# A change to a kernel

A Trainium2 kernel in raw Bass. Each change is traced through the code before it is run; then its result is given, and at the end why.

## The inputs

The reference program's inputs, by name, type and shape:

~~~text
x: float32 [8, 256, 128]
cond_64: float32 [8, 64]
mask_BxS_bf1: bool [8, 256]
L0_cond_g_norm: float32 [128]
L0_cond_Wq: float32 [128, 1024]
L0_cond_Wkv: float32 [128, 128]
L0_cond_q_scale: float32 [64]
L0_cond_k_scale: float32 [64]
L0_cond_null_attn_bias: float32 [16]
L0_cond_w0: float32 [1, 128]
L0_cond_b0: float32 [128]
L0_cond_g0: float32 [128]
L0_cond_w1: float32 [128, 128]
L0_cond_b1: float32 [128]
L0_cond_g1: float32 [128]
L0_cond_w2: float32 [128, 16]
L0_cond_b2: float32 [16]
L0_cond_Wout: float32 [1024, 128]
L0_cond_g_out: float32 [128]
L0_ffn_clip_x: float32 [1]
L0_ffn_clip_down: float32 [1]
L0_ffn_w_gate: float32 [352, 128]
L0_ffn_w_up: float32 [352, 128]
L0_ffn_w_down: float32 [128, 352]
~~~

## The kernel

This version passes the check below. Parts that the changes do not touch are left out, as marked.

~~~python
from contextlib import ExitStack
import concourse.bass as bass
from concourse import mybir
F32 = mybir.dt.float32
F32R = mybir.dt.float32r
BF16 = mybir.dt.bfloat16
I8 = mybir.dt.int8
I32 = mybir.dt.int32
U8 = mybir.dt.uint8
U16 = mybir.dt.uint16
ALU = mybir.AluOpType
ACT = mybir.ActivationFunctionType
AX = mybir.AxisListType
P = 128
B, N, C = 8, 256, 128
H, D = 16, 64
HP = H // 2
I = 352
# ... lines 19 to 25 left out
KEYS1 = N + 2
KEYS0 = P + 1
KEYS = 2 * KEYS1
BW = N + 2
TABW = N + P - 1
GB = 4
GH = H // GB
class Group:
    def __init__(self, at):
        self.at = at
# ... lines 36 to 47 left out
        self.kT = self.next if self.g == 1 + late else None
# ... lines 49 to 51 left out
def heads(at):
    b, h = at // GB, at % GB * GH
    return [(b * H + h + i, b % 2, h + i) for i in range(GH)]
# ... lines 55 to 59 left out
    for at in range(LOOP):
        group(Group(at))
def build(nc, x, cond, mask, g_norm, Wq, Wkv, q_scale, k_scale, null_bias, w0, b0, g0, w1, b1, g1, w2, b2,
          Wout, g_out, clip_x, clip_down, w_gate, w_up, w_down, out):
    table_dram = nc.dram_tensor("relative_table", [H, TABW], F32, kind="Internal")
    with ExitStack() as ctx:
# ... lines 66 to 69 left out
        prob = sb("prob", [P, 2, H, KEYS])
        early = prob[:, 1, :, :].rearrange("p h k -> p (h k)")
        wq = early[:, 0:H * D]
        xT0 = early[:, H * D + 4 * C:H * D + 4 * C + N]
        hid, hidn = (early[:, at:at + 2 * C].rearrange("p (t c) -> p t c", t=2) for at in (H * D, H * D + 2 * C))
        late = prob[:, 0, :, :].rearrange("p h k -> p (h k)")
        wrow = late[:, 0:3 * IT * P].rearrange("p (k t c) -> p k t c", k=3, t=IT)
        ident = sb("ident", [P, P])
        identb = sb("identb", [P, P], BF16)
        neghalf = sb("neghalf", [P, 16])
        X = sb("X", [P, 2 * B, C])
        gcol = sb("gcol", [P, 1])
        wqh = sb("wqh", [P, H * D], F32R)
        wql = sb("wql", [P, H * D], F32R)
# ... lines 84 to 91 left out
        vnull = sb("vnull", [P, HP, 2 * H])
        unull = sb("unull", [P, 2, C])
        sel = sb("sel", [P, 2])
        nb = sb("nb", [P, H])
        mask_u = sb("mask_u", [1, B * N], U8)
        mask_min = sb("mask_min", [1, 1], I32)
        mrow = sb("mrow", [1, B, KEYS1 + KEYS0], BF16)
        ones_row = sb("ones_row", [1, P], BF16)
        bias = sb("bias", [P, H, BW])
        w0b, b0b, g0b, b1b, g1b = (sb(n, [P, C]) for n in ("w0b", "b0b", "g0b", "b1b", "g1b"))
        w1s = sb("w1s", [P, C])
        w2s = sb("w2s", [P, H])
        b2c = sb("b2c", [H, 1])
        pos_i = sb("pos_i", [P, 2], I32)
        pos = sb("pos", [P, 2])
        hidT = sb("hidT", [P, N])
        table = sb("table", [H, TABW])
# ... lines 109 to 124 left out
        xTh = [sb(f"xTh{i}", [P, N], F32R) for i in range(2)]
        xTl = [sb(f"xTl{i}", [P, N], F32R) for i in range(2)]
        xTr = sb("xTr", [P, N])
# ... lines 128 to 133 left out
        kT = [sb(f"kT{i}", [P, KEYS1]) for i in range(2)]
# ... lines 135 to 138 left out
        qT = [sb(f"qT{i}", [P, HP, N]) for i in range(2)]
        score = sb("score", [P, 4, KEYS])
        negmax = sb("negmax", [P, 2, H, 2])
        rowsum = sb("rowsum", [P, 2, H, 2])
        rrow = sb("rrow", [P, 2, H, 2])
        pT = sb("pT", [P, 4, 3 * P])
        pTe = sb("pTe", [P, 4, 3 * P])
        oT = sb("oT", [P, 2, HP, N])
        pnT = sb("pnT", [P, P])
# ... lines 148 to 151 left out
        yT = sb("yT", [P, B * N])
# ... lines 153 to 159 left out
        words = B * N // 4
# ... lines 161 to 166 left out
        table_load = sb("table_load", [P, 3])
        sgu = sb("sgu", [P, 2, IT])
        spare = prob[:, :, :, :].rearrange("p a h k -> p (a h k)")
        hT = spare[:, 0:IT * B * N].rearrange("p (f n) -> p f n", f=IT)
        res = spare[:, IT * B * N:(IT + 1) * B * N].rearrange("p (t c) -> p t c", c=C)
        hmax = sb("hmax", [P, 4 * IT])
        last_gate, last_up = (spare[:, IT * B * N + 1024 * a:IT * B * N + 1024 * (a + 1)]
# ... lines 174 to 177 left out
        front, back = psum("front", 2), psum("back", 2)
        bank = [two[:, i, :] for two in (front, back) for i in range(2)]
        bank += [psum(f"bank{i}", 1)[:, 0, :] for i in range(4, 8)]
        score_ps = bank[0:4]
        val_ps, q_ps, qT_ps, misc = bank[4:8]
        front_tails, back_tails = front[:, :, 3 * P:4 * P], back[:, :, 3 * P:4 * P]
        def halves(ps):
            return ps[:, 0:N].rearrange("p (t c) -> p t c", t=2)
        def y_turned(m):
            return front_tails if m < B - 2 else halves(qT_ps)
        def null_out(m):
            return (bank[3][:, 3 * P:4 * P] if m < B - 1 else qT_ps[:, 0:P])[0:2 * H, :]
        def y_out(t):
# ... lines 191 to 197 stand in the diff
        table_pad, table_out, stored = sem("table_pad"), sem("table_out"), sem("stored")
        ld_v, sel_ready, min_ready = sem("ld_v"), sem("sel_ready"), sem("min_ready")
        ld_bias = [sem(f"ld_bias{k}") for k in range(4)]
        consts = sem("consts")
        iota_done = sem("iota_done")
        wkv_ready, wq_ready, qks_ready = sem("wkv_ready"), sem("wq_ready"), sem("qks_ready")
        mask_ready = sem("mask_ready")
        mlp_v, mlp_stat, mlp_a, mlp_t, mlp_p = (sem(n) for n in ("mlp_v", "mlp_stat", "mlp_a", "mlp_t", "mlp_p"))
        null_v, null_a = sem("null_v"), sem("null_a")
        null_column, null_zero = sem("null_column"), sem("null_zero")
        w_v, w_t, w_a = sem("w_v"), sem("w_t"), sem("w_a")
        ffn_w = sem("ffn_w")
        x_stat, x_aggr, x_eps, x_rstd, x_norm = (sem(n) for n in ("x_stat", "x_aggr", "x_eps", "x_rstd", "x_norm"))
# ... lines 211 to 214 left out
        wq_high, wq_low, ld_w1 = sem("wq_high"), sem("wq_low"), sem("ld_w1")
        k_n2, k_clamp, k_rk, kz_ready, kT_done, kT_ready = (sem(n) for n in (
            "k_n2", "k_clamp", "k_rk", "kz_ready", "kT_done", "kT_ready"))
        q_done, q_sq, q_n2, q_clamp, q_rq, q_norm, qT_done, qT_ready = (sem(n) for n in (
            "q_done", "q_sq", "q_n2", "q_clamp", "q_rq", "q_norm", "qT_done", "qT_ready"))
# ... lines 220 to 234 left out
        x8, h8, last_ready, last_done, scaled, v_ready = (sem(n) for n in (
            "x8", "h8", "last_ready", "last_done", "scaled", "v_ready"))
        x_dram = x.rearrange("b (t p) c -> p (b t) c", p=P)
        out_dram = out.rearrange("b (t p) c -> p (b t) c", p=P)
        def row(v):
            return v.partition_broadcast(P)
        def col(v):
            return v.rearrange("(p a) -> p a", a=1)
        block = ctx.enter_context(nc.Block())
        @block.sync
        def _(sp):
            sp.dma_start(X[:, 0:2, :], x_dram[:, 0:2, :]).then_inc(ld_x0, 16)
            for dst, src in ((gcol[:, :], col(g_norm)), (wkv[:, :], Wkv)):
# ... lines 248 to 255 stand in the diff
            sp.dma_start(X[:, 2:, :], x_dram[:, 2:, :]).then_inc(ld_x, 16)
            sp.dma_start(wout[:, :, :], Wout.rearrange("(k p) c -> p k c", p=P)).then_inc(ld_wout, 16)
            sp.wait_ge(mlp_v, 8)
            sp.wait_ge(table_pad, 1)
            sp.dma_start(table_dram.ap(), table[:, :]).then_inc(table_out, 16)
            sp.wait_ge(table_out, 16)
            for k in range(4):
                for blk in range(2):
                    toeplitz = bass.AP(table_dram, 4 * k * TABW + blk * P, [[1, P], [TABW, 4], [1, P]])
                    sp.dma_start(bias[:, 4 * k:4 * k + 4, blk * (P + 1) + 1:(blk + 1) * (P + 1)], toeplitz)\
                      .then_inc(ld_bias[k], 16)
            for dst, src in ((gout[:, :], col(g_out)),
                             (clips[:, 0:1], row(clip_x)), (clips[:, 1:2], row(clip_down))):
                sp.dma_start(dst, src).then_inc(ld_misc, 16)
            sp.wait_ge(w_pad, 2)
            for dst, src in ((wrow[:, 0, 0:IT - 1, :], w_gate[0:(IT - 1) * P, :].rearrange("(t p) c -> p t c", p=P)),
# ... lines 272 to 275 left out
                sp.dma_start(dst, src).then_inc(ld_ffn, 16)
            for k in range(4):
                if k < 3:
                    sp.wait_ge(res_ready[k], 1)
                else:
                    sp.wait_ge(res_last, 1)
                sp.dma_start(out_dram[:, 4 * k:4 * k + 4, :], res[:, 4 * k:4 * k + 4, :]).then_inc(stored, 16)
            sp.wait_ge(stored, 16 * 4)
        @block.gpsimd
        def _(pool):
            pool.memset(ident[:, :], 0.0).then_inc(consts, 1)
            pool.memset(neghalf[:, :], -0.5).then_inc(consts, 1)
            pool.iota(pos_i[:, :], pattern=[[P, 2]], base=0, channel_multiplier=1).then_inc(iota_done, 1)
            pool.wait_ge(consts, 2)
            pool.affine_select(out=ident[:, :], in_=ident[:, :], compare_op=ALU.not_equal, fill=1.0, base=0,
# ... lines 291 to 296 stand in the diff
                    pool.tensor_scalar(src, src, EPS, 1.0, ALU.add, ALU.mult).then_inc(clamped, 1)
                else:
                    pool.tensor_scalar(src, src, 1e-24, None, ALU.max).then_inc(clamped, 1)
                pool.wait_ge(clamped, n + 1)
                pool.tensor_tensor(dst, src, neghalf[:, 0:width], ALU.pow).then_inc(done, 1)
            def x_power(n):
                power(mv[:, :, 1], rstd[:, :], n, 2, lambda: held(pool, x_aggr, 2 * (n + 1), pool_passed),
                      x_eps, x_rstd, True)
            def k_power(n):
                power(kn2[:, 0:2], rk[:, 0:2], n, 2, lambda: held(pool, k_n2, 2 * (n + 1), pool_passed),
                      k_clamp, k_rk, False)
            def q_power(c, q):
                power(qn2[:, q, :], rq[:, q, :], c, 8, lambda: held(pool, q_n2, c + 1, pool_passed),
                      q_clamp, q_rq, False)
            def y_power(m):
                power(omv[:, :, 1], ors[:, :], m, 2, lambda: held(pool, y_aggr, 2 * (m + 1), pool_passed),
                      y_eps, y_rstd, True)
            def mlp_power(layer):
                pool.wait_ge(mlp_v, 3 + 3 * layer)
# ... lines 316 to 325 stand in the diff
            for q in range(2):
                q_power(q, q)
            pool.wait_ge(ld_null, 16)
            pool.tensor_copy(bias[:, :, 0:1], nb[:, :].unsqueeze(2)).then_inc(null_column, 1)
            q_power(2, 2)
            x_power(1)
            q_power(3, 3)
            pool.wait_ge(wq_high, 1)
            pool.tensor_tensor(wql[:, :], wq[:, :], wqh[:, :].bitcast(F32), ALU.subtract).then_inc(wq_low, 1)
            def normalise(pair):
                held(pool, inverted, pair[0][0] // 2 + 1, pool_passed)
                for _, par, h in pair:
                    for t, cols in ((1, slice(0, KEYS1)), (0, slice(KEYS1, KEYS1 + KEYS0))):
                        pool.tensor_scalar(prob[:, par, h, cols], prob[:, par, h, cols], rrow[:, par, h, t:t + 1],
                                           1.0, ALU.mult, ALU.mult).then_inc(normed, 1)
            def group(s):
                if s.kT is not None:
                    k_power(s.kT)
# ... lines 344 to 364 left out
                y_power(B - 1)
            over_groups(group)
            ending()
            pool.wait_ge(f_v, 2)
            pool.tensor_scalar(sgu[:, :, :], wsc[:, 0:2, :], asc[:, 0:1], 1.0, ALU.mult, ALU.mult).then_inc(sgu_ready, 1)
            for k in range(4):
                pool.wait_ge(last_ready, 2 * (k + 1))
                pool.tensor_tensor(hT[:, IT - 1, 512 * k:512 * k + 512], last_gate[:, k % 2, :], last_up[:, k % 2, :],
                                   ALU.mult).then_inc(last_done, 1)
            pool.wait_ge(scaled, 2)
            pool.tensor_tensor(res[:, 4:8, :], res[:, 4:8, :], X[:, 4:8, :], ALU.add).then_inc(res_ready[1], 1)
        @block.scalar
        def _(act):
# ... lines 378 to 383 stand in the diff
                act.dma_start(dst, src).then_inc(ld_v, 16)
            def xT_evac(n, ps):
                act.wait_ge(xT_done, n + 1)
                if n > 1:
                    act.wait_ge(xT_low, n - 1)
                act.copy(halves(xTh[n % 2]), ps).then_inc(xT_ready, 1)
                act.copy(halves(xTr), ps[:, ::-1, ::-1]).then_inc(xT_ready, 1)
            def kv_evac(n, ps):
                act.wait_ge(kv_done, n + 1)
                act.copy(kv[:, :, :], ps).then_inc(kv_ready, 1)
            def v_copy(n):
                if n > 1:
                    act.wait_ge(o_done, GB * (n - 1))
                act.wait_ge(kv_ready, n + 1)
                act.copy(val[n % 2][:, :, :], kv[:, :, D:2 * D]).then_inc(v_ready, 1)
            def kT_evac(n, ps):
                act.wait_ge(kT_done, n + 1)
                act.copy(kT[n % 2][:, :].rearrange("p (b k) -> p b k", b=2)[:, :, 1:P + 1], ps).then_inc(kT_ready, 1)
            def yT_evac(m):
# ... lines 403 to 405 left out
                act.activation(halves(yT[:, m * N:m * N + N]), y_turned(m), ACT.Copy,
                               scale=gout[:, 0:1]).then_inc(yT_ready, 1)
            def q_square(c, ps):
                act.wait_ge(q_done, c + 1)
                act.wait_ge(q_n2, c) if c > 0 else None
                act.activation(sq[:, :, :], ps[:, :].rearrange("p (h d) -> p h d", d=D), ACT.Square).then_inc(q_sq, 1)
            def mlp_silu(layer):
                act.wait_ge(mlp_v, 4 + 3 * layer)
                act.wait_ge(mlp_p, 2 * layer + 2)
                for t in range(2):
                    last = act.activation(hid[:, t, :], hidn[:, t, :], ACT.Silu, scale=mrs[:, t:t + 1])
                last.then_inc(mlp_a, 1)
            def mlp_turned(layer):
                act.wait_ge(mlp_t, 2 * layer + 1)
                act.copy(hidT[:, :], bank[0][:, 0:N]).then_inc(mlp_a, 1)
            act.wait_ge(consts, 2)
            act.activation(table_load[:, 0:1], neghalf[:, 0:1], ACT.Silu)
            mlp_silu(0)
            act.wait_ge(xT_done, 1)
# ... lines 425 to 450 stand in the diff
                for t in range(2):
                    dst = vnull[a * D:a * D + D, :, :].rearrange("p k h -> p (k h)")[:, 2 * a + t::2 * H + 4]
                    act.copy(dst, vcol[a * D:a * D + D, 0:1].broadcast_to([D, HP])).then_inc(vnull_ready, 1)
            def exponent(head):
                g, par, h = head
                for t, cols in ((1, slice(0, KEYS1)), (0, slice(KEYS1, KEYS1 + KEYS0))):
                    act.wait_ge(scored, 2 * g + (1 if t else 2))
                    act.activation(prob[:, par, h, cols], score[:, h % 4, cols], ACT.Exp, scale=-1.0,
                                   bias=negmax[:, par, h, t:t + 1],
                                   accum_out=rowsum[:, par, h, t:t + 1]).then_inc(exped, 1)
            def pT_evac(at, i):
                g, _, h = heads(at)[i]
                act.wait_ge(pT_done, g + 1)
                if at > 0:
                    act.wait_ge(o_done, at - 1 if at == LOOP + 1 else at)
                act.copy(pT[:, h % 4, :], bank[i][:, 0:3 * P]).then_inc(pT_ready, 1)
            def null_evac(m):
                act.wait_ge(n_done, m + 1)
                act.copy(pnT[0:2 * H, :], null_out(m)).then_inc(n_ready, 1)
            def wT_evac(k):
                act.wait_ge(w_t, k + 1)
                act.copy(wT[:, k, :, :], score_ps[k % 2][:, 0:IT * P].rearrange("p (t c) -> p t c", t=IT))\
                   .then_inc(w_a, 1)
            def group(s):
                if s.quarter is not None and s.quarter >= 4:
                    q_square(s.quarter, q_ps)
# ... lines 477 to 479 left out
                if s.g == 2 and s.next is not None:
                    v_copy(s.next)
                exponent(heads(s.at)[0])
                if s.at == 0:
                    xT_evac(1, halves(misc))
# ... lines 485 to 488 left out
                if s.kv is not None:
                    kv_evac(s.kv, front_tails)
# ... lines 491 to 495 left out
                if s.kT is not None:
                    kT_evac(s.kT, front_tails)
# ... lines 498 to 501 left out
                if s.first and s.g == 1:
                    act.wait_ge(unull_done, 1)
                    act.wait_ge(null_zero, 2)
                    act.wait_ge(sel_ready, 1)
                    for t in range(2):
                        act.activation(unull[0:2 * H, t, :], misc[0:2 * H, 0:C], ACT.Copy,
                                       scale=sel[0:2 * H, t:t + 1]).then_inc(unull_ready, 1)
                if s.first and s.g == 3:
                    act.wait_ge(ld_misc, 16 * 3)
                    act.activation(sig[:, :], clips[:, :], ACT.Exp, scale=-1.0).then_inc(sig_exp, 1)
            def ending():
# ... lines 513 to 531 left out
                act.copy(sdrow[:, :], score_ps[1][:, 0:C]).then_inc(w_a, 1)
# ... lines 533 to 535 left out
            act.activation(table_load[:, 2:3], neghalf[:, 0:1], ACT.Silu)
            for k in range(4):
                for f in range(IT):
# ... lines 539 to 547 left out
                    else:
                        if k > 1:
                            act.wait_ge(last_done, k - 1)
                        if k < 2:
                            cols = slice(512 * (k + 2), 512 * (k + 2) + 512)
                            act.wait_ge(x8, k + 3)
                            act.copy(xqb[:, cols], xq[:, cols]).then_inc(xq_ready, 1)
# ... lines 555 to 558 left out
            for k in range(4):
                for f in range(IT):
                    act.wait_ge(h8, k * IT + f + 1)
                    act.copy(hqb[:, f, 512 * k:512 * k + 512], hq[:, f, 512 * k:512 * k + 512]).then_inc(hq_ready, 1)
        @block.tensor
        def _(pe):
            def xT_make(n, t, ps):
                if t == 0:
                    pe.wait_ge(x_norm, 2 * (n + 1))
                product = pe.transpose(ps[:, t, :], xn[:, t, :], ident[:, :])
# ... lines 569 to 576 left out
            def kT_make(n, t, ps):
                if t == 0:
                    pe.wait_ge(kz_ready, n + 1)
                product = pe.transpose(ps[:, t, :], kz[:, t, :], ident[:, :])
                if t == 1:
                    product.then_inc(kT_done, 1)
            def yT_make(m, t):
                if t == 0:
                    pe.wait_ge(y_norm, 2 * (m + 1))
                    if m >= B - 2:
                        pe.wait_ge(qT_ready, GB * B)
                product = pe.transpose(y_turned(m)[:, t, :], yn[:, t, :], ident[:, :])
                if t == 1:
                    product.then_inc(yT_done, 1)
            def q_make(c, q, par, ps):
                pe.wait_ge(q_norm, c)
                for xx, ww in ((xTh, wqh), (xTh, wql), (xTl, wqh)):
                    last = pe.matmul(ps[:, :], xx[par][:, P * (q % 2):P * (q % 2) + P],
                                     ww[:, 512 * (q // 2):512 * (q // 2) + 512], start=xx is xTh and ww is wqh,
# ... lines 596 to 601 stand in the diff
                pe.wait_ge(q_norm, c + 1)
                if c > 0:
                    pe.wait_ge(qT_ready, c)
                for k in range(4):
# ... lines 606 to 621 stand in the diff
            pe.wait_ge(ld_w1, 16)
            for t in range(2):
                last = pe.matmul(bank[1][:, t * P:t * P + P], hidT[:, t * P:t * P + P], w1s[:, :], start=True, stop=True)
            last.then_inc(mlp_t, 1)
            pe.wait_ge(wkv_ready, 1)
            for t in range(2):
                kv_make(0, t, halves(misc))
# ... lines 629 to 649 stand in the diff
            def w_turn(k):
                if k == 0:
                    pe.wait_ge(ident_b, 1)
                    pe.wait_ge(scored, 2 * B * H)
                pe.wait_ge(w_v, 3 + k)
                if k > 1:
                    pe.wait_ge(w_a, k - 1)
                for t in range(IT):
                    last = pe.matmul(score_ps[k % 2][:, t * P:t * P + P], wintb[:, k, t, :], identb[:, :],
                                     start=True, stop=True)
                last.then_inc(w_t, 1)
            def down_scale_turn():
                pe.wait_ge(w_a, 2)
                pe.wait_ge(w_v, 6)
                pe.matmul(score_ps[1][:, 0:C], wrow[:, 2, 0, :], ident[:, :], start=True, stop=True).then_inc(w_t, 1)
            def null_output():
# ... lines 666 to 668 left out
                for k in range(HP):
                    last = pe.matmul(misc[0:2 * H, 0:C], vnull[:, k, :], wout[:, k, :], start=k == 0,
                                     stop=k == HP - 1)
                last.then_inc(unull_done, 1)
            def null_weights(m):
                pe.transpose(null_out(m), prob[:, m % 2, :, :].rearrange("p h k -> p (h k)")[:, ::KEYS1],
                             ident[:, :]).then_inc(n_done, 1)
# ... lines 676 to 683 left out
                            pe.wait_ge(y_norm, 2 * m)
                k = 2 * g + pair
                for t in range(2):
                    pe.matmul(y_out(t), oT[:, m % 2, k, t * P:t * P + P], wout[:, k, :], start=k + t == 0,
                              stop=False, skip_group_check=True)
            def y_null(m):
                pe.wait_ge(n_ready, m + 1)
                for t in range(2):
                    pe.matmul(y_out(t), pnT[:, :], unull[:, t, :], start=False, stop=True,
                              skip_group_check=True).then_inc(y_done, 1)
            def scores(s, pair, masked):
                g, par, h = heads(s.at)[2 * pair]
                banks = score_ps[2 * pair:2 * pair + 2]
# ... lines 697 to 703 stand in the diff
                                  start=True, stop=True)
                for t, at, c0 in ((1, 0, 0), (0, KEYS1, P + 1)):
                    for a in range(2):
                        rows = slice(a * D, a * D + D)
                        product = pe.matmul(banks[a][:, at:at + KEYS1 - c0],
                                            qT[par][rows, h // 2, t * P:t * P + P], kT[par][rows, c0:KEYS1],
                                            start=not masked, stop=True, skip_group_check=True)
                        if t == 0:
                            product.then_inc(s_done, 1)
            def values(at):
                m, g = at // GB, at % GB
                if at == LOOP:
                    pe.wait_ge(pTe_ready, GH)
# ... lines 717 to 725 left out
                for pair in range(2):
                    for blk, c0, c1, i0 in ((1, 0, N, 0), (0, N, N + P, P)):
                        for a in range(2):
                            last = pe.matmul(ps[a * D:a * D + D, pair * N + i0:pair * N + N], val[m % 2][:, blk, :],
                                             turned[:, 2 * pair + a, c0:c1], start=blk == 1, stop=blk == 0,
                                             skip_group_check=True)
                last.then_inc(o_done, 1)
            def low_make(s, t):
                if s.kv is not None:
                    kv_make(s.kv, t, front_tails)
                if s.kT is not None:
                    kT_make(s.kT, t, front_tails)
# ... lines 738 to 741 left out
            def low_out(s):
                if s.kv is not None:
                    pe.wait_ge(kv_ready, s.kv + 1)
                if s.kT is not None:
                    pe.wait_ge(kT_ready, s.kT + 1)
# ... lines 747 to 750 left out
            def turn(s, i):
                g, par, h = heads(s.turned)[i]
# ... lines 753 to 756 left out
                if g == H * B - 1:
# ... lines 758 to 764 left out
                for k, c0 in enumerate((KEYS1 + 1, P + 2, 1)):
                    product = pe.transpose(bank[i][:, k * P:k * P + P], prob[:, par, h, c0:c0 + P], ident[:, :])
# ... lines 767 to 781 left out
            def ending(masked):
# ... lines 783 to 813 left out
                        y_products(at, pair)
                y_null(s.null)
                for k in range(3):
                    w_turn(k)
                down_scale_turn()
                keep_busy(8, q_ps)
            def group(s, masked):
                if s.at == 2:
                    first_scores(s, masked)
                    values(s.summed)
                    second_scores(s, masked)
                else:
                    if s.summed is not None:
                        values(s.summed)
                    first_scores(s, masked)
                    if s.at == 0:
                        keep_busy(6, bank[5])
                    second_scores(s, masked)
                if s.at == 0:
                    for t in range(2):
                        xT_make(1, t, halves(misc))
                if s.at == 1:
                    null_output()
                if s.summed is not None:
                    y_products(s.summed, 0)
                    y_products(s.summed, 1)
                if s.g == 1 and s.prev is not None:
                    y_null(s.prev)
                if s.turned is not None:
                    turn(s, 0)
                    turn(s, 1)
                if s.quarter is not None:
                    qT_make(s.quarter)
# ... lines 847 to 855 left out
            def over_partitions(k):
                pe.wait_ge(f_v, 1 + 3 * k)
                pe.transpose(misc[:, 0:P], amax[:, k:k + 1].broadcast_to([P, P]), ident[:, :]).then_inc(spread, 1)
            def ffn():
                for t in range(2):
                    yT_make(B - 1, t)
                keep_busy(8, q_ps)
                over_partitions(0)
                keep_busy(12, q_ps)
# ... lines 865 to 877 left out
                for k in range(3):
# ... lines 879 to 881 left out
                    for j in range(4):
                        i0 = (4 * k + j) * P
                        for f in range(IT):
                            last = pe.matmul(down_ps[k % 2][:, j * P:j * P + P], hqb[:, f, i0:i0 + P], wT[:, 2, f, :],
                                             start=f == 0, stop=f == IT - 1)
                    last.then_inc(down_done, 1)
# ... lines 888 to 895 left out
            with pe.If(least == ALL_KEYS):
# ... lines 897 to 905 left out
        def _(dve):
            def x_stats(n):
                for t in range(2):
                    dve.bn_stats(stat[:, t, :], X[:, 2 * n + t, :]).then_inc(x_stat, 1)
# ... lines 910 to 912 left out
            def x_normalise(n):
                dve.wait_ge(x_rstd, n + 1)
                dve.wait_ge(x_aggr, 2 * (n + 1))
                for t in range(2):
                    dve.tensor_scalar(xn[:, t, :], X[:, 2 * n + t, :], mv[:, t, 0:1], rstd[:, t:t + 1],
                                      ALU.subtract, ALU.mult).then_inc(x_norm, 1)
            def xT_split_low(n, par):
                dve.wait_ge(xT_ready, 2 * (n + 1))
                dve.tensor_tensor(xTl[par][:, :], xTr[:, ::-1], xTh[par][:, :].bitcast(F32),
                                  ALU.subtract).then_inc(xT_low, 1)
            def k_norm2(n):
                dve.wait_ge(kv_ready, n + 1)
                for t in range(2):
                    dve.tensor_tensor_reduce(ksq[:, t, :], kv[:, t, 0:D], kv[:, t, 0:D], 1.0, 0.0,
                                             ALU.mult, ALU.add, kn2[:, t:t + 1]).then_inc(k_n2, 1)
            def k_scale_out(src, t):
                dst = kz[:, t, :].rearrange("p (a r) -> p a r", r=D)
                return dve.scalar_tensor_tensor(dst, src.unsqueeze(1).broadcast_to([P, 2, D]), rk[:, t:t + 1],
                                                qks[:, :].unsqueeze(1).broadcast_to([P, 2, D]), ALU.mult, ALU.mult)
            def k_normalise(n):
                dve.wait_ge(k_rk, n + 1)
                for t in range(2):
                    last = k_scale_out(kv[:, t, 0:D], t)
                last.then_inc(kz_ready, 1)
            def q_norm2(c, q):
                dve.wait_ge(q_sq, c + 1)
                dve.tensor_reduce(qn2[:, q, :], sq[:, :, :], AX.X, ALU.add).then_inc(q_n2, 1)
            def q_normalise(c, q, ps):
                dve.wait_ge(q_rq, c + 1)
                if c > 0:
                    dve.wait_ge(qT_done, c)
                dve.tensor_tensor(qn[:, :, :], ps[:, :].rearrange("p (h d) -> p h d", d=D),
                                  rq[:, q, :].unsqueeze(2).broadcast_to([P, 8, D]), ALU.mult).then_inc(q_norm, 1)
            def qT_evac(c, q, par):
                dve.wait_ge(qT_done, c + 1)
                dve.tensor_copy(qT[par][:, 4 * (q // 2):4 * (q // 2) + 4, P * (q % 2):P * (q % 2) + P],
                                qT_ps[:, :].rearrange("p (k i) -> p k i", k=4)).then_inc(qT_ready, 1)
            def mlp_centre(k, g):
                dve.wait_ge(mlp_v, k)
                for t in range(2):
                    last = dve.bn_stats(mst[:, t, :], hid[:, t, :])
                last.then_inc(mlp_stat, 1)
                dve.wait_ge(mlp_stat, k // 3 + (k % 3) // 2)
                for t in range(2):
                    last = dve.bn_aggr(mmv[:, t, :], mst[:, t, :])
                last.then_inc(mlp_v, 1)
                dve.wait_ge(mlp_v, k + 1)
                for t in range(2):
                    last = dve.scalar_tensor_tensor(hidn[:, t, :], hid[:, t, :], mmv[:, t, 0:1], g[:, :],
                                                    ALU.subtract, ALU.mult)
                last.then_inc(mlp_v, 1)
            dve.wait_ge(iota_done, 1)
            dve.tensor_copy(pos[:, :], pos_i[:, :]).then_inc(mlp_v, 1)
            dve.wait_ge(ld_x0, 16)
            x_stats(0)
            dve.wait_ge(mlp_v, 1)
            dve.wait_ge(ld_mlp0, 16 * 3)
            for t in range(2):
                last = dve.scalar_tensor_tensor(hid[:, t, :], w0b[:, :], pos[:, t:t + 1], b0b[:, :], ALU.mult, ALU.add)
            last.then_inc(mlp_v, 1)
            mlp_centre(2, g0b)
            x_normalise(0)
            dve.wait_ge(ld_kv, 16 * 2)
            dve.tensor_scalar(wkv[:, :], wkv[:, :], gcol[:, 0:1], None, ALU.mult).then_inc(wkv_ready, 1)
# ... lines 977 to 983 stand in the diff
            dve.memset(ones_row[0:1, :], 1.0).then_inc(mask_ready, 1)
            dve.wait_ge(consts, 3)
            dve.tensor_reduce(sel[:, ::-1], ident[:, 0:2 * H].rearrange("p (h t) -> p t h", t=2), AX.X,
                              ALU.add).then_inc(sel_ready, 1)
            dve.wait_ge(mlp_t, 2)
            dve.wait_ge(ld_mlp, 16 * 2)
# ... lines 990 to 1010 stand in the diff
            dve.wait_ge(ld_x, 16)
# ... lines 1012 to 1019 stand in the diff
                    dve.wait_ge(ld_ffn, 16 * 5)
                    dve.tensor_reduce(wmax[:, 0:2, :], wrow[:, 0:2, :, :], AX.X, ALU.max,
                                      apply_absolute_value=True).then_inc(w_v, 1)
                if h == 1:
                    dve.tensor_reduce(wmax[:, 2, 0:1], wrow[:, 2, :, :].rearrange("p t c -> p (t c)"), AX.X, ALU.max,
                                      apply_absolute_value=True).then_inc(w_v, 1)
                    dve.wait_ge(w_v, 2)
                    dve.tensor_copy(wmax[:, 2, 1:IT], wmax[:, 2, 0:1].broadcast_to([P, IT - 1])).then_inc(ffn_w, 1)
                    dve.wait_ge(ffn_w, 1)
                    dve.tensor_scalar(wsc[:, :, :], wmax[:, :, :], 1.0 / QMAX, 1e-30, ALU.mult,
                                      ALU.max).then_inc(ffn_w, 1)
                    dve.wait_ge(ffn_w, 2)
# ... lines 1032 to 1048 left out
            def score_pair(pair):
                for g, par, h in pair:
                    held(dve, s_done, g + 1, dve_passed)
                    ps = score_ps[h % 4]
                    for t, c0, w in ((1, 0, KEYS1), (0, KEYS1, KEYS0)):
                        dve.tensor_tensor_reduce(score[:, h % 4, c0:c0 + w], ps[:, c0:c0 + w], bias[:, h, 0:w],
                                                 -1.0, -3.0 * NEG, ALU.add, ALU.min,
                                                 negmax[:, par, h, t:t + 1]).then_inc(scored, 1)
            def invert(pair):
                g, par, h = pair[0]
                dve.wait_ge(exped, 2 * g + 4)
                dve.reciprocal(rrow[:, par, h:h + 2, :], rowsum[:, par, h:h + 2, :]).then_inc(inverted, 1)
# ... lines 1061 to 1072 left out
            def yT_absmax(m):
                dve.wait_ge(yT_ready, m + 1)
                dve.tensor_reduce(ymax[:, m:m + 1], yT[:, m * N:m * N + N], AX.X, ALU.max,
                                  apply_absolute_value=True).then_inc(y_max, 1)
            def clip_scales():
                dve.wait_ge(sig_exp, 1)
                dve.tensor_scalar(sig[:, :], sig[:, :], 1.0, None, ALU.add).then_inc(sig_ready, 1)
                dve.wait_ge(sig_ready, 1)
                dve.reciprocal(sig[:, :], sig[:, :]).then_inc(sig_ready, 1)
            def last_normalise():
                _, par, h = heads(GB * B - 1)[3]
                dve.wait_ge(inverted, 2 * GB * B)
                for t, cols in ((1, slice(0, KEYS1)), (0, slice(KEYS1, KEYS1 + KEYS0))):
                    dve.tensor_scalar(prob[:, par, h, cols], prob[:, par, h, cols], rrow[:, par, h, t:t + 1],
                                      None, ALU.mult).then_inc(last_normed, 1)
            def group(s):
                if s.quarter >= 4:
                    q_norm2(s.quarter, s.quarter % 4)
                if s.summed is not None:
                    oT_copy(s.summed)
                if s.g == 2 and s.prev is not None:
                    y_normalise(s.prev)
                if s.first:
                    dve.wait_ge(ld_bias[s.g], 16 * 2)
                score_pair(heads(s.at)[0:2])
                if s.turned is not None:
                    invert(heads(s.turned)[2:4])
                if s.kT is not None:
# ... lines 1101 to 1108 stand in the diff
                if s.quarter > 2:
                    qT_evac(s.quarter, s.quarter % 4, s.quarter // 4 % 2)
                if s.at == 1:
                    xT_split_low(1, 1)
                    x_stats(2)
                if s.at == 2:
                    x_normalise(2)
                if s.at == GB:
                    xT_split_low(2, 0)
                if s.kv is not None:
                    k_norm2(s.kv)
                if s.g == 0 and s.prev is not None and s.b + 2 < B:
                    x_normalise(s.b + 2)
# ... lines 1122 to 1129 left out
            def pTe_copy(i):
                dve.wait_ge(pT_done, heads(LOOP)[i][0] + 1)
                dve.tensor_copy(pTe[:, i, :], bank[i][:, 0:3 * P]).then_inc(pTe_ready, 1)
# ... lines 1133 to 1165 left out
            dve.tensor_reduce(yraw[:, :], qT_ps[:, 0:N], AX.X, ALU.max, apply_absolute_value=True).then_inc(raw_max, 1)
# ... lines 1167 to 1169 left out
            def scales(k):
                dve.wait_ge(sig_ready, 2)
                dve.wait_ge(spread, k + 1)
                dve.tensor_reduce(gmax[:, k:k + 1], misc[:, 0:P], AX.X, ALU.max).then_inc(g_max, 1)
# ... lines 1174 to 1179 left out
            def h_absmax(k, f):
# ... lines 1181 to 1184 left out
                dve.tensor_reduce(hmax[:, k * IT + f:k * IT + f + 1], hT[:, f, 512 * k:512 * k + 512], AX.X, ALU.max,
                                  apply_absolute_value=True).then_inc(hmax_ready, 1)
            dve.wait_ge(y_max, B)
            dve.tensor_reduce(amax[:, 0:1], ymax[:, :], AX.X, ALU.max, apply_absolute_value=True).then_inc(f_v, 1)
# ... lines 1189 to 1211 left out
            dve.tensor_reduce(amax[:, 1:2], hmax[:, :], AX.X, ALU.max).then_inc(f_v, 1)
# ... lines 1213 to 1217 left out
            def down_scale(k):
# ... lines 1219 to 1221 left out
                if k != 1:
                    dve.wait_ge(scaled, k + 1)
                    dve.tensor_tensor(res[:, 4 * k:4 * k + 4, :], res[:, 4 * k:4 * k + 4, :], X[:, 4 * k:4 * k + 4, :],
                                      ALU.add).then_inc(res_ready[k], 1)
# ... lines 1226 to 1238 left out
            dve.tensor_tensor(res[:, 12:16, :], res[:, 12:16, :], X[:, 12:16, :], ALU.add).then_inc(res_last, 1)
# ... lines 1240 to 1243 left out
_OUTS = [((B, N, C), 'float32')]
# ... lines 1245 to 1262 left out
~~~

## The check

Each version is built for the chip and then run in the instruction-level simulator with its race detector on. The run must end, and the outputs must be finite and agree with the reference within bounds. A version can fail by a data race, a semaphore race, a deadlock, NaN or inf, wrong values, a read of memory that it has not written, or a refusal by the build. The simulator fills memory that was never written with NaN and refuses most reads of bytes that still belong to an earlier tile. The race detector takes semaphore waits and drains, with what follows from them, as order. Queue order serves between TensorE's matmuls and transposes, except in the row-tile case below; on another engine it does not order a compute instruction's write after an earlier compute instruction's read, whatever the distance. It also counts as data races, when nothing orders them, two engines on one PSUM bank and 32-partition quadrant, reads included; two matmuls from different row tiles of one tiling mode into one bank and quadrant; and two Pool instructions in which different Q7 cores both read or both write the same 16 partitions, the cores being counted from each operand's start partition. A wait on an engine's compute instruction covers its earlier compute instructions. Most reads of SBUF or PSUM bytes last written under another tensor's name are refused, padding included.

## Change 1, to the kernel above

~~~diff
--- before.py
+++ after.py
@@ -191,7 +191,7 @@
             return misc[:, t * P:t * P + P]
         gate_ps, up_ps, down_ps = bank[0:3], bank[3:6], bank[6:8]
         last_down_ps = bank[2:6]
-        q_ps0 = [bank[i] for i in (5, 2, 3, 4)]
+        q_ps0 = [bank[i] for i in (5, 2, 4, 5)]
         ld_x0, ld_x, ld_kv, ld_wq, ld_keys, ld_mlp0, ld_mlp, ld_w2, ld_mask, ld_null, ld_misc, ld_wout, ld_ffn = (
             sem(n) for n in ("ld_x0", "ld_x", "ld_kv", "ld_wq", "ld_keys", "ld_mlp0", "ld_mlp", "ld_w2", "ld_mask",
                              "ld_null", "ld_misc", "ld_wout", "ld_ffn"))
@@ -248,8 +248,6 @@
                 sp.dma_start(dst, src).then_inc(ld_kv, 16)
             sp.dma_start(wq[:, :], Wq).then_inc(ld_wq, 16)
             sp.dma_start(mask_u[:, :], mask.rearrange("(a b) n -> a (b n)", a=1)).then_inc(ld_mask, 16)
-            for dst, src in ((b1b[:, :], row(b1)), (g1b[:, :], row(g1))):
-                sp.dma_start(dst, src).then_inc(ld_mlp, 16)
             for dst, src in ((w2s[:, :], w2), (b2c[:, :], col(b2))):
                 sp.dma_start(dst, src).then_inc(ld_w2, 16)
             sp.dma_start(nb[:, :], row(null_bias)).then_inc(ld_null, 16)
@@ -291,6 +289,10 @@
                                pattern=[[-1, P]], channel_multiplier=1).then_inc(consts, 1)
             pool.memset(bias[:, :, P + 1:P + 2], NEG).then_inc(consts, 1)
             pool.memset(table[:, 0:P - 1], NEG).then_inc(table_pad, 1)
+            pool.memset(mrow[:, :, 0:KEYS1 + 1:P + 1], 0.0).then_inc(consts, 1)
+            pool.memset(vnull[:, :, :], 0.0).then_inc(consts, 1)
+            pool.memset(unull[:, :, :], 0.0).then_inc(null_zero, 1)
+            pool.memset(pnT[:, :], 0.0).then_inc(null_zero, 1)
             def power(src, dst, n, width, before, clamped, done, eps):
                 before()
                 if eps:
@@ -316,10 +318,6 @@
                 power(mmv[:, :, 1], mrs[:, :], 2 * layer, 2, lambda: None, mlp_p, mlp_p, True)
             x_power(0)
             mlp_power(0)
-            pool.memset(mrow[:, :, 0:KEYS1 + 1:P + 1], 0.0).then_inc(consts, 1)
-            pool.memset(vnull[:, :, :], 0.0).then_inc(consts, 1)
-            pool.memset(unull[:, :, :], 0.0).then_inc(null_zero, 1)
-            pool.memset(pnT[:, :], 0.0).then_inc(null_zero, 1)
             mlp_power(1)
             pool.wait_ge(null_v, 1)
             power(kn2[:, :], rk[:, :], 0, 3, lambda: held(pool, k_n2, 2, pool_passed), k_clamp, k_rk, False)
@@ -378,6 +376,8 @@
             for dst, src in ((w0b[:, :], row(w0[0])), (b0b[:, :], row(b0)), (g0b[:, :], row(g0))):
                 act.dma_start(dst, src).then_inc(ld_mlp0, 16)
             act.dma_start(w1s[:, :], w1).then_inc(ld_w1, 16)
+            for dst, src in ((b1b[:, :], row(b1)), (g1b[:, :], row(g1))):
+                act.dma_start(dst, src).then_inc(ld_mlp, 16)
             for dst, src in ((condk[:, :], row(cond[0])), (qs[:, :], row(q_scale)), (ks[:, :], row(k_scale))):
                 act.dma_start(dst, src).then_inc(ld_keys, 16)
             for dst, src in ((vcol[0:D, :], col(cond[1])), (vcol[D:P, :], col(cond[1]))):
@@ -425,26 +425,26 @@
             act.copy(xT0[:, :], misc[:, 0:N]).then_inc(xT_ready, 1)
             act.copy(xTr[:, :], misc[:, 0:N][:, ::-1]).then_inc(xT_ready, 1)
             mlp_turned(0)
+            kv_evac(0, halves(misc))
+            q_square(0, q_ps0[0])
+            q_square(1, q_ps0[1])
+            mlp_silu(1)
+            mlp_turned(1)
+            q_square(2, q_ps0[2])
+            act.wait_ge(kT_done, 1)
+            for par in range(2):
+                act.copy(kT[par][:, 0:KEYS1:P + 1], misc[:, 2 * P:2 * P + 2]).then_inc(null_a, 1)
+            kT_evac(0, halves(misc))
+            v_copy(0)
+            act.activation(table_load[:, 1:2], neghalf[:, 0:1], ACT.Exp)
+            q_square(3, q_ps0[3])
+            act.wait_ge(wq_ready, 1)
+            act.copy(wqh[:, :], wq[:, :]).then_inc(wq_high, 1)
             act.wait_ge(ld_mask, 16)
             act.wait_ge(consts, 5)
             keys1 = mrow[0:1, :, 0:KEYS1].rearrange("p b (t k) -> p b t k", t=2)[:, :, :, 1:P + 1]
             mask_v = mask_u[:, :].rearrange("p (b n) -> p b n", b=B)[:, :, ::-1].rearrange("p b (t k) -> p b t k", t=2)
             act.activation(keys1, mask_v, ACT.Copy, scale=-NEG, bias=NEG).then_inc(mask_ready, 1)
-            kv_evac(0, halves(misc))
-            q_square(0, q_ps0[0])
-            mlp_silu(1)
-            mlp_turned(1)
-            q_square(1, q_ps0[1])
-            act.activation(table_load[:, 1:2], neghalf[:, 0:1], ACT.Exp)
-            act.wait_ge(kT_done, 1)
-            for par in range(2):
-                act.copy(kT[par][:, 0:KEYS1:P + 1], misc[:, 2 * P:2 * P + 2]).then_inc(null_a, 1)
-            kT_evac(0, halves(misc))
-            v_copy(0)
-            for q in range(2):
-                q_square(q + 2, q_ps0[q + 2])
-            act.wait_ge(wq_ready, 1)
-            act.copy(wqh[:, :], wq[:, :]).then_inc(wq_high, 1)
             act.wait_ge(ld_v, 16 * 2)
             act.wait_ge(consts, 6)
             for a in range(2):
@@ -596,6 +596,8 @@
                                      stop=xx is xTl)
                 last.then_inc(q_done, 1)
             def q_make_first(q):
+                if q == 3:
+                    pe.wait_ge(q_norm, 1)
                 pe.matmul(q_ps0[q][:, :], xT0[:, P * (q % 2):P * (q % 2) + P],
                           wq[:, 512 * (q // 2):512 * (q // 2) + 512], start=True, stop=True).then_inc(q_done, 1)
             def qT_make(c):
@@ -606,16 +608,18 @@
                     head_pair = qn[:, 2 * k:2 * k + 2, :].rearrange("p a d -> p (a d)")
                     last = pe.transpose(qT_ps[:, k * P:k * P + P], head_pair, ident[:, :])
                 last.then_inc(qT_done, 1)
-            def mlp_turn(layer):
-                pe.wait_ge(mlp_a, 2 * layer + 1)
-                for t in range(2):
-                    last = pe.transpose(bank[0][:, t * P:t * P + P], hid[:, t, :], ident[:, :])
-                last.then_inc(mlp_t, 1)
-                pe.wait_ge(mlp_a, 2 * layer + 2)
             def keep_busy(count, ps):
                 for _ in range(count):
                     pe.transpose(ps[:, 0:P], ident[:, :], ident[:, :])
+            def mlp_turn(layer):
+                pe.wait_ge(mlp_a, 2 * layer + 1)
+                for t in range(2):
+                    last = pe.transpose(bank[0][:, t * P:t * P + P], hid[:, t, :], ident[:, :])
+                last.then_inc(mlp_t, 1)
+                keep_busy(3, qT_ps)
+                pe.wait_ge(mlp_a, 2 * layer + 2)
             pe.wait_ge(consts, 3)
+            keep_busy(40, qT_ps)
             for t in range(2):
                 xT_make(0, t, halves(misc))
             mlp_turn(0)
@@ -629,21 +633,23 @@
             pe.wait_ge(wq_ready, 1)
             q_make_first(0)
             q_make_first(1)
+            q_make_first(2)
             mlp_turn(1)
             pe.wait_ge(ld_w2, 16 * 2)
             pe.matmul(bank[1][0:H, 0:N], w2s[:, :], hidT[:, :], start=True, stop=True).then_inc(mlp_t, 1)
-            pe.wait_ge(min_ready, 1)
-            least = pe.value_load(mask_min[:, :])
             pe.wait_ge(kv_ready, 1)
             pe.wait_ge(kz_ready, 1)
             pe.transpose(misc[:, 2 * P:3 * P], kz[:, 2, :], ident[:, :])
             for t in range(2):
                 kT_make(0, t, halves(misc))
-            q_make_first(2)
+            keep_busy(6, qT_ps)
             qT_make(0)
             q_make_first(3)
             pe.wait_ge(null_a, 2)
             pe.wait_ge(kT_ready, 1)
+            keep_busy(6, misc)
+            pe.wait_ge(min_ready, 1)
+            least = pe.value_load(mask_min[:, :])
             keep_busy(6, misc)
             qT_make(1)
             keep_busy(6, misc)
@@ -697,7 +703,7 @@
                 if g >= GH:
                     pe.wait_ge(scored, 2 * (g - 2))
                 if s.at == 0 and pair == 1:
-                    pe.wait_ge(q_norm, 3)
+                    pe.wait_ge(q_norm, 2)
                 if masked:
                     for a in range(2):
                         pe.matmul(banks[a][:, 0:KEYS1 + KEYS0], ones_row[:, :], mrow[:, s.b, :],
@@ -977,7 +983,6 @@
             dve.wait_ge(ld_wq, 16)
             dve.tensor_scalar(wq[:, :], wq[:, :], gcol[:, 0:1], None, ALU.mult).then_inc(wq_ready, 1)
             dve.wait_ge(ld_mask, 16)
-            dve.tensor_reduce(mask_min[:, :], mask_u[:, :].bitcast(U16), AX.X, ALU.min).then_inc(min_ready, 1)
             mask_v = mask_u[:, :].rearrange("p (b n) -> p b n", b=B)
             dve.tensor_scalar(mrow[0:1, :, KEYS1 + 1:KEYS1 + P + 1], mask_v[:, :, ::-1][:, :, P:N], 1.0, -NEG,
                               ALU.subtract, ALU.mult).then_inc(mask_ready, 1)
@@ -990,21 +995,22 @@
             dve.tensor_tensor(hid[:, :, :], bank[1][:, 0:N].rearrange("p (t c) -> p t c", t=2),
                               b1b[:, :].unsqueeze(1).broadcast_to([P, 2, C]), ALU.add).then_inc(mlp_v, 1)
             mlp_centre(5, g1b)
+            k_norm2(0)
             dve.wait_ge(ld_keys, 16 * 3)
             dve.tensor_tensor_reduce(ksq[:, 2, :], condk[:, :], condk[:, :], 1.0, 0.0, ALU.mult, ALU.add,
                                      kn2[:, 2:3]).then_inc(null_v, 1)
-            k_norm2(0)
             dve.scalar_tensor_tensor(qks[:, :], qs[:, :], SCALE, ks[:, :], ALU.mult, ALU.mult).then_inc(qks_ready, 1)
             q_norm2(0, 0)
-            dve.wait_ge(mlp_t, 4)
-            dve.wait_ge(ld_w2, 16 * 2)
-            dve.tensor_scalar(table[:, P - 1:TABW], bank[1][0:H, 0:N], b2c[:, 0:1], None, ALU.add).then_inc(mlp_v, 1)
+            q_norm2(1, 1)
             dve.wait_ge(qks_ready, 1)
             dve.wait_ge(k_rk, 1)
             k_scale_out(condk[:, :], 2)
             k_normalise(0)
-            q_norm2(1, 1)
+            dve.wait_ge(mlp_t, 4)
+            dve.wait_ge(ld_w2, 16 * 2)
+            dve.tensor_scalar(table[:, P - 1:TABW], bank[1][0:H, 0:N], b2c[:, 0:1], None, ALU.add).then_inc(mlp_v, 1)
             q_normalise(0, 0, q_ps0[0])
+            dve.tensor_reduce(mask_min[:, :], mask_u[:, :].bitcast(U16), AX.X, ALU.min).then_inc(min_ready, 1)
             q_norm2(2, 2)
             qT_evac(0, 0, 0)
             q_normalise(1, 1, q_ps0[1])
@@ -1012,8 +1018,6 @@
             x_stats(1)
             qT_evac(1, 1, 0)
             q_norm2(3, 3)
-            q_normalise(2, 2, q_ps0[2])
-            x_normalise(1)
             def ffn_weights(h):
                 if h == 0:
                     dve.tensor_copy(identb[:, :], ident[:, :]).then_inc(ident_b, 1)
@@ -1101,8 +1105,11 @@
                     k_normalise(s.kT)
                 if s.quarter >= 4:
                     q_normalise(s.quarter, s.quarter % 4, q_ps)
+                if s.at == 0:
+                    q_normalise(2, 2, q_ps0[2])
                 score_pair(heads(s.at)[2:4])
                 if s.at == 0:
+                    x_normalise(1)
                     qT_evac(2, 2, 0)
                     q_normalise(3, 3, q_ps0[3])
                 invert(heads(s.at)[0:2])
~~~

### Trace

1. Hunks in order.
 - `q_ps0` becomes banks (5, 2, 4, 5) instead of (5, 2, 3, 4).
 - SP loses the `b1b`/`g1b` loads (`ld_mlp`), and ACT gains them.
 - Pool memsets of `mrow`, `vnull`, `unull`, `pnT` move ahead of `x_power(0)` (`consts` 5 and 6, `null_zero` 1 and 2).
 - ACT start-up is reordered: `q_square(1)` precedes `mlp_silu(1)`, `q_square(2)` precedes the kT copies, and the mask copy comes after `wqh`.
 - PE: `q_make_first(3)` waits `q_norm` 1, `keep_busy` moves and gets more calls on bank 6 and misc, `q_make_first(2)` is earlier, the `min_ready` wait is later, and second scores wait `q_norm` 2 instead of 3.
 - DVE: `mask_min`, `k_norm2(0)`, `q_norm2(1,1)` and the table write move. `q_normalise(2,2)` and `x_normalise(1)` move into group 0.

2. Do the moved DMAs keep their counts? Two loads at +16 each give 32, and DVE waits `ld_mlp, 16 * 2`. No printed DMA still on SP adds to `ld_mlp`, so the total is unchanged.

3. Pool memsets. `consts` runs ident 1, neghalf 2, select 3, bias 4, mrow 5, vnull 6, all from Pool. The `>= 5` and `>= 6` waits on ACT still name the same writes. The `mrow` memset covers columns 0, 129 and 258. DVE writes 259 and up, while ACT writes 1..128 and 130..257, so the bytes are disjoint. The four tensors have their own names.

4. Can the start-up deadlock? ACT `q_square(1)` waits `q_done` 2 and `q_n2` 1.
 - `q_n2` 1 comes from DVE `q_norm2(0, 0)`, after `mlp_centre(5, g1b)` and `k_norm2(0)`. These need `mlp_t` 2 and `kv_ready` 1, both produced without `mlp_silu(1)`.
 - DVE `q_norm2(1, 1)` then gets `q_sq` 2. ACT goes on to `mlp_silu(1)`, giving `mlp_a` 3, and PE `mlp_turn(1)` gives `mlp_t` 3, then the w2 product gives 4.
 - DVE has already issued `k_normalise(0)`; it takes `mlp_t` 4, writes the table, and does `q_normalise(0)`, giving `q_norm` 1.
 - PE needs `kz_ready` 1 (given), then `qT_make(0)` and `q_make_first(3)` need `q_norm` 1. ACT `q_square(3)` needs `q_done` 4 and `q_n2` 3, the latter from `q_norm2(2, 2)` after `q_sq` 3.
 - Pool: `q_power(2)`, then `x_power(1)` on `x_stats(1)`, then `q_power(3)`. No cycle appears.

5. Reuse of bank 5 by quarter 3. Its first contents are read by `q_square(0)` and `q_normalise(0, 0, q_ps0[0])`. The new `pe.wait_ge(q_norm, 1)` covers the DVE read, and through `q_rq`, `q_n2` and `q_sq` the ACT read. Closed for the write in `q_make_first(3)`.

6. Banks 2 and 3 under second scores. Only quarter 1 (bank 2) lies there now; `q_normalise(1)` is the second `q_norm`, so `pe.wait_ge(q_norm, 2)` is exact. Quarter 2 in bank 4 is read by `q_normalise(2)` in group 0, where `s.summed` is None for PE, so `values` does not yet write `val_ps`.

7. Does anything write bank 5 between `q_make_first(3)` and its last reader? Readers are ACT `q_square(3, q_ps0[3])` and DVE `q_normalise(3, 3, q_ps0[3])`, the latter in group 0 after `score_pair(heads(s.at)[2:4])`. The PE group, which the diff does not touch, has:
 `first_scores(s, masked)`, `if s.at == 0: keep_busy(6, bank[5])`, `second_scores(s, masked)`.
 `keep_busy` is `pe.transpose(ps[:, 0:P], ident, ident)`, so six identity transposes overwrite bank 5 columns 0..127. Before the change bank 5 held only quarter 0, finished at `q_norm` 1, and quarter 3 was in bank 4. Now it holds live quarter 3.

8. Order against the DVE read. `score_pair` of heads 2 and 3 waits `s_done` 3 and 4, given by second scores, which PE issues after the transposes. Hence `q_normalise(3)` certainly reads the identity in columns 0..127, where q for heads 8 and 9, tokens 128..255 of batch 0, should be. It also scales by a norm taken from other data. That is a value error on every schedule.

9. Order against the ACT read. `q_square(3)` reads all 512 columns of bank 5 and signals `q_sq` 4. DVE takes that only in `q_norm2(3, 3)`, after `qT_evac(1, 1, 0)`. PE's printed waits from `q_make_first(3)` up to `keep_busy(6, bank[5])` are as follows.
 - `null_a` 2 and `kT_ready` 1 come from ACT instructions before `q_square(3)`.
 - `min_ready` 1 comes from DVE before `q_norm2(2, 2)`.
 - `q_norm` 2 and `qT_ready` 1 in `qT_make(1)` are given before DVE waits `q_sq` 4.
 - First scores need `qT_ready` 2, that is `qT_evac(1, 1, 0)`, still ahead of `q_norm2(3, 3)`.
 None covers `q_square(3)`. PE writing and ACT reading one bank in all four quadrants are therefore unordered. The Trainium skill's PSUM page names exactly this pair, a TensorE write and a ScalarE read on one bank and quadrant, as a collision.

10. Can an unseen wait close it? The body of `first_scores` and the branch lines are left out. A `mask_ready` 3 wait would cover `q_square(3)`, since ACT now writes the mask after it. It would be needed only on the masked side; on the `least == ALL_KEYS` side no printed line requires it. If such a wait were met, step 8 would still leave wrong values.

11. `x_normalise(1)` in group 0. It waits `x_rstd` 2 and `x_aggr` 4. PE `xT_make(1, ...)` waits `x_norm` 4 after second scores, and DVE reaches it after their `s_done`. `x_stats(2)` follows at `s.at == 1`. No cycle.

12. Extra `keep_busy` on `qT_ps` all runs before `qT_make(0)`, when bank 6 has no reader. The calls on misc follow `null_a` 2 and `kT_ready` 1, which cover ACT's reads.

13. Weighing. The fault is quarter 3 placed in bank 5, which group 0 still uses as scratch. It is met first as an unordered PE write against the ACT square of bank 5. The overwritten q, which would give finite wrong values, comes next. A data race is the forecast, with wrong values as the alternative if a hidden wait orders the square.

Verdict before the run: it fails with a data race (chance of passing: 4 in 100).

### Result

The version failed with a data race.

~~~text
PsumBankConflict: PSUM bank conflict (core 0): PE WRITE(bank5) and the earlier Activation READ(bank5) both use PSUM bank 5, partitions 0-31, and nothing orders them: the earlier instruction is Activation instruction #30 and engine PE is only synchronized with Activation instructions through #27.
Prior Instruction I-847 : ACT Activation wait:S[q_n2]>=3 out=[dt.float32@sq_set:[[512, 128], [1, 512]]] in=[dt.float32@bank5_set:[[512, 128], [1, 512]], 0, 1, 0] func=ActivationFunctionType.Square  update:S[q_sq]++1
Current Instruction I-2141 :  PE Matmult out=[dt.float32@bank5_set:[[512, 128], [1, 128]]] in=[dt.float32@ident_set:[[128, 128], [1, 128]], dt.float32@ident_set:[[128, 128], [1, 128]]] start_tensor_calc=True stop_tensor_calc=True is_transpose=True tile_size=(128, 128) tile_position=(0, 0) 
~~~

## Trying a fix

Steps 7 and 9 found it. PE I-2141 is the first transpose of `keep_busy(6, bank[5])`; Activation #30, I-847, is `q_square(3)` with `q_n2` at 3. PE is ordered only through Activation #27. `misc` takes the scratch, so quarter 3 keeps bank 5 and step 8's overwrite ends too.

~~~diff
--- before.py
+++ after.py
@@ -834,5 +834,5 @@
                     first_scores(s, masked)
                     if s.at == 0:
-                        keep_busy(6, bank[5])
+                        keep_busy(6, misc)
                     second_scores(s, masked)
                 if s.at == 0:
~~~

Start-up already writes scratch to `misc` after `null_a` 2 and `kT_ready` 1, and its next printed content, `xT_make(1)`, comes after second scores. Bank 5 then keeps quarter 3 until `q_norm` 4, which later `q_make` calls wait for. No count or space changes. The remaining risk is a fault in the reordered start-up that this one hid, or a left-out use of `misc` or banks 4 and 5 in group 0. Chance of passing: 85 in 100.

The patched version passed the check.

The pass confirms that group 0 can use bank 7 as scratch on the simulated paths, and it bears out the forecast; the patched version was not run on a chip. The patch cures the fault: the dummy writes no longer touch quarter 3, and no wait is added. All six transposes and the whole change are kept. The printed code shows no second place to mend.

## Why change 1 failed

The deciding rule is that two engines may not use one PSUM bank and quadrant with nothing ordering them. It comes from the check. The Trainium skill's PSUM page describes it on the chip as a hardware error with wrong data for colliding readers, so on a chip the square could read wrong data if the accesses overlap in time. Before the change the scratch line was harmless: bank 5 held only quarter 0, already read, and quarter 3 was in bank 4.

The trace in hindsight. The forecast was right. Step 7 decided it by finding live quarter 3 under the scratch transposes, and step 9 by listing PE's waits. Step 9's "First scores need `qT_ready` 2" and step 6's "`s.summed` is None" rest on left-out lines. Step 10's doubt about a hidden wait is settled by the message for the transpose that it names: none covered the square there. Step 8's overwritten quarter was not observed by itself, but it follows from PE queue order and `s_done`. Its sentence on the norm does not hold on every schedule: the norms of heads 8 and 9 come from other data only if ACT squares bank 5 before the transposes, and from the identity itself if it squares after them. The patched version does not have it, since group 0 no longer uses bank 5 as scratch there.

To carry over. When a change moves live data to another PSUM bank, search every use of that bank under all its names, dummy warm-up transposes included, and check that each later write that would replace the new contents is ordered after their last reader.
